# A change to a kernel

A Trainium2 kernel in raw Bass. Each change is traced through the code before it is run; then its result is given, and at the end why.

## The inputs

The reference program's inputs, by name, type and shape:

~~~text
x: float32 [6250, 64]
src: int32 [206250]
dst: int32 [206250]
edge_attr_16: float32 [206250, 16]
edge_attr_32: float32 [206250, 32]
L0_gnn_W1: float32 [80, 64]
L0_gnn_b1: float32 [64]
L0_gnn_Wres: float32 [64, 64]
L0_gnn_bres: float32 [64]
L1_gnn_Wq0: float32 [64, 64]
L1_gnn_bq0: float32 [64]
L1_gnn_Wk0: float32 [64, 64]
L1_gnn_bk0: float32 [64]
L1_gnn_Wv0: float32 [64, 64]
L1_gnn_bv0: float32 [64]
L1_gnn_We0: float32 [32, 64]
L1_gnn_Ws0: float32 [64, 64]
L1_gnn_bs0: float32 [64]
L1_gnn_Wq1: float32 [64, 64]
L1_gnn_bq1: float32 [64]
L1_gnn_Wk1: float32 [64, 64]
L1_gnn_bk1: float32 [64]
L1_gnn_Wv1: float32 [64, 64]
L1_gnn_bv1: float32 [64]
L1_gnn_We1: float32 [32, 64]
L1_gnn_Ws1: float32 [64, 64]
L1_gnn_bs1: float32 [64]
L1_gnn_Wq2: float32 [64, 64]
L1_gnn_bq2: float32 [64]
L1_gnn_Wk2: float32 [64, 64]
L1_gnn_bk2: float32 [64]
L1_gnn_Wv2: float32 [64, 64]
L1_gnn_bv2: float32 [64]
L1_gnn_We2: float32 [32, 64]
L1_gnn_Ws2: float32 [64, 64]
L1_gnn_bs2: float32 [64]
L1_gnn_prelu_a: float32 []
~~~

## The kernel

This version passes the check below. Parts that the changes do not touch are left out, as marked.

~~~python
import numpy as np
from contextlib import ExitStack
import concourse.bass as bass
from concourse import mybir
F32 = mybir.dt.float32
I32 = mybir.dt.int32
I16 = mybir.dt.int16
BF16 = mybir.dt.bfloat16
ALU = mybir.AluOpType
ACT = mybir.ActivationFunctionType
AX = mybir.AxisListType
BIG = 2.0 ** 99
EPS = 1e-5
T = 8
BE = 128 * T
BIAS = 6
W = 42
SL = 4
class Sizes:
    def __init__(self, n, e):
        self.n = n
        self.e = e
        self.blocks = -(-e // BE)
        self.blocks += self.blocks % 2
        self.tiles = -(-(n + 1 + W) // 128)
        self.nc = self.tiles * 128
        self.idle = n + 1
        self.peel = (self.blocks - 3) % 3
        self.smax = W + self.blocks + -(-(n + 1) // W) + 3 + 3
        assert self.idle + W <= self.nc and self.smax <= 512
class At:
    def __init__(self, i, c):
        self.i, self.c = i, c
    def __add__(self, d):
        return At(self.i, self.c + d)
    def __sub__(self, d):
        return At(self.i, self.c - d)
    @property
    def slot(self):
        return self.c % 3
    def times(self, k, add):
        return self.i * k + (self.c // 3 * k + add)
    def value(self):
        return self.i * 3 + self.c
def gnn_program(nc, z, a):
    ctx = ExitStack()
    with ctx:
        build(nc, z, a, ctx)
def build(nc, z, a, ctx):
    B, NCOL, NT, SM = z.blocks, z.nc, z.tiles, z.smax
    N = z.n
    def sb(name, shape, dt=F32):
        return ctx.enter_context(nc.sbuf_tensor(name, shape, dt))
    def pb(name, shape, dt=F32):
        return ctx.enter_context(nc.psum_tensor(name, shape, dt))
    def sem(name):
        return ctx.enter_context(nc.semaphore(name))
    XR = sb("XR", [128, NT, 64])
    WK = sb("WK", [128, NT, 64])
    hT = sb("hT", [65, NCOL])
    acc = sb("acc", [66, NCOL])
    SQ = sb("SQ", [128, NT, 64])
# ... lines 63 to 96 left out
    G = [Gall[:, 128 * T * u:128 * T * u + 128 * T].rearrange("p (j c) -> p j c", c=128) for u in range(3)]
# ... lines 98 to 103 left out
    O = [sb(f"O{u}", [128, T, W]) for u in range(3)]
    Ob = [sb(f"Ob{u}", [128, T, W], BF16) for u in range(3)]
# ... lines 106 to 108 left out
    vj = [sb(f"vj{u}", [128, T, 64]) for u in range(3)]
    vals = [sb(f"vals{u}", [128, T, 66]) for u in range(3)]
    al = [sb(f"al{u}", [128, 2 * T]) for u in range(3)]
    tb = [sb(f"tb{u}", [16, 128]) for u in range(3)]
# ... lines 113 to 115 left out
    cont = [sb(f"cont{u}", [128, 1]) for u in range(3)]
# ... lines 117 to 121 left out
    X = sb("X", [W, 2, T + 1])
# ... lines 123 to 126 left out
    fb = sb("fb", [W, 66])
    dd = sb("dd", [128, T, 2])
    pE = [pb(f"pE{u}", [128, T * 64]) for u in range(3)]
    pY = pb("pY", [128, 512])
# ... lines 131 to 138 left out
    def dram(name, shape, dt=F32):
        return nc.dram_tensor(name, shape, dt, kind="Internal").ap()
    PT = dram("PT", [NCOL, 192], BF16)
    D16 = dram("D16", [B, BE], I16)
    KV = [dram(f"KV{l}", [NCOL, 128]) for l in range(3)]
    QT = [dram(f"QT{l}", [NCOL, 192], BF16) for l in range(3)]
    def place(names):
        return {n: k + 1 for k, n in enumerate(names)}
    def row(v, m):
        return v.rearrange("(a m) -> a m", a=1) if m else v
# ... lines 149 to 155 left out
    NWL = 4 + T + 3 * (6 + 4 + 2) + 1
    W_ALL = 16 * NWL
    HB = B // 2
# ... lines 159 to 185 left out
    def scalar_setup(e):
        e.dma_start(fl[:, 0, :], a["dst_first"]).then_inc(s_fl, 16)
        e.dma_start(fl[:, 1, :], a["dst_last"]).then_inc(s_fl, 16)
    def pool_setup(e):
# ... lines 190 to 204 left out
        e.wait_ge(su_G, pSG["hone"])
        e.memset(acc[:, :], 0.0).then_inc(su_G, 1)
    def vector_setup(e):
        e.memset(bd16[:, :], 0.0).then_inc(su_V, 1)
# ... lines 209 to 301 left out
        for u in range(3):
            e.memset(flg[u][:, :], 0.0).then_inc(su_V, 1)
            e.memset(vals[u][:, :, 64:66], 1.0).then_inc(su_V, 1)
    def tensor_setup(e):
        e.wait_ge(su_V, pSV["step0"])
# ... lines 307 to 320 left out
    NG = -(-NT // 4)
    tiles_of = [min(4, NT - 4 * c) for c in range(NG)]
    PART = 4
# ... lines 324 to 327 left out
    def node_phase(name, kind, w, H, kv, qt):
# ... lines 329 to 389 left out
        pV, pP, pA, pG_ = place(oV), place(oP), place(oA), place(oG)
        def round_of(c):
            return next(n for n, r in enumerate(rounds) if c in r[0])
        def cells(c):
            return slice(4 * c, 4 * c + tiles_of[c])
        def cover(c, j):
            return slice(512 * c + 128 * j, 512 * c + 128 * j + 128)
# ... lines 397 to 416 left out
        def fold_P(e, c):
            ra = (pS, pG)[c % 2]
            if c >= 2:
                e.wait_ge(own["V"], pV["avg", c - 2])
            for j in range(tiles_of[c]):
                p = e.transpose(ra[:, rows * j:rows * j + rows], acc[0:rows, cover(c, j)], ident[0:rows, 0:rows])
            p.then_inc(own["P"], 1)
        def columns_P(e, c):
            if norm:
                e.wait_ge(own["V"], pV["nrm", round_of(c)])
            else:
                e.wait_ge(own["V"], pV[end_V, c])
            if c >= 2:
                e.wait_ge(own["A"], pA["col", c - 2])
            for j in range(tiles_of[c]):
                p = e.transpose(col_bank[c % 2][0:64, 128 * j:128 * j + 128], WK[:, 4 * c + j, :], ident[:, :])
            p.then_inc(own["P"], 1)
        def rows_P(e, c):
            e.wait_ge(own["A"], pA["col", c])
            if c >= 2:
                e.wait_ge(own["A"], pA["ev", c - 2])
            for j in range(tiles_of[c]):
                p = e.matmul(kv_bank[c % 2][:, 128 * j:128 * j + 128], hT[:, cover(c, j)], wn[:, w, 0:128],
                             start=True, stop=True)
            p.then_inc(own["P"], 1)
        def query_P(e, c):
            e.wait_ge(own["A"], pA["col", c])
            if c >= 2:
                e.wait_ge(own["A"], pA["sk", c - 2])
            for j in range(tiles_of[c]):
                p = e.matmul(q_bank[c % 2][:, 128 * j:128 * j + 128], hT[:, cover(c, j)], wn[:, w, 128:256],
                             start=True, stop=True)
            p.then_inc(own["P"], 1)
# ... lines 450 to 470 left out
        def columns_A(e, c):
            e.wait_ge(own["P"], pP["tr", c])
            e.activation(hT[0:64, 512 * c:512 * c + 128 * tiles_of[c]],
                         col_bank[c % 2][0:64, 0:128 * tiles_of[c]], func).then_inc(own["A"], 1)
        def rows_A(e, c):
            g, m = c % SL, tiles_of[c]
            if before_kv[c]:
                e.wait_ge(s_kv[g], before_kv[c])
            e.wait_ge(own["P"], pP["mm", c])
            e.activation(stg[:, g, 0:m, 0:128], kv_bank[c % 2][:, 0:128 * m].rearrange("p (t c) -> p t c", t=m),
                         ACT.Copy).then_inc(own["A"], 1)
        def query_A(e, c):
            g, m = c % SL, tiles_of[c]
            both = q_bank[c % 2][:, 0:128 * m].rearrange("p (t c) -> p t c", t=m)
            if c >= SL:
                e.wait_ge(own["V"], pV["lo", c - SL])
            e.wait_ge(own["P"], pP["qs", c])
            e.activation(stg[:, g, 0:m, 128:192], both[:, :, 0:64], ACT.Copy).then_inc(own["A"], 1)
            e.activation(SQ[:, cells(c), :], both[:, :, 64:128], ACT.Copy).then_inc(own["A"], 1)
            if before_qt[c]:
                e.wait_ge(s_qt[g], before_qt[c])
            e.wait_ge(own["A"], pA["qf", c])
            e.activation(stq[:, g, 0:m, 0:64], stg[:, g, 0:m, 128:192], ACT.Copy).then_inc(own["A"], 1)
        def sync(e):
            if kv is not None:
                for c in range(NG):
                    e.wait_ge(own["A"], pA["ev", c])
                    e.dma_start(kv[512 * c:512 * c + 128 * tiles_of[c], :].rearrange("(t p) c -> p t c", p=128),
                                stg[:, c % SL, 0:tiles_of[c], 0:128]).then_inc(s_kv[c % SL], 16)
            for c in range(NG):
                e.wait_ge(own["V"], pV["lo", c])
                e.dma_start(qt[512 * c:512 * c + 128 * tiles_of[c], :].rearrange("(t p) c -> p t c", p=128),
                            stq[:, c % SL, 0:tiles_of[c], :]).then_inc(s_qt[c % SL], 16)
        def pool(e):
            for c in range(NG):
                e.wait_ge(own["P"], pP["ftr", c])
                e.memset(acc[:, 512 * c:512 * c + 128 * tiles_of[c]], 0.0).then_inc(own["G"], 1)
        def vector(e, ready):
            for s, v in ready:
# ... lines 510 to 536 left out
            e.tensor_tensor(val, val, skip, ALU.add).then_inc(own["V"], 1)
            e.wait_ge(own["V"], pV["val", c])
            if kind == "mean":
                e.scalar_tensor_tensor(xr, val, 0.0, xr, ALU.max, ALU.add).then_inc(own["V"], 1)
            elif kind == "last":
                e.tensor_tensor(xr, xr, val, ALU.add).then_inc(own["V"], 1)
            else:
                e.tensor_scalar(skip, val, 0.0, pra[:, 0:1], ALU.min, ALU.mult).then_inc(own["V"], 1)
                e.wait_ge(own["V"], pV["neg", c])
                e.scalar_tensor_tensor(val, val, 0.0, skip, ALU.max, ALU.add).then_inc(own["V"], 1)
        def norm_V_ops(e, n, fo):
# ... lines 548 to 551 left out
            e.tensor_reduce(st[:, 0, ts], XR[:, ts, :], AX.X, ALU.add).then_inc(own["V"], 1)
            e.wait_ge(own["V"], pV["sum", n])
            e.tensor_scalar(st[:, 0, ts], st[:, 0, ts], 1.0 / 64, None, ALU.mult).then_inc(own["V"], 1)
            e.wait_ge(own["V"], pV["mean", n])
            e.tensor_tensor(WK[:, ts, :], XR[:, ts, :], wide[0], ALU.subtract).then_inc(own["V"], 1)
            e.wait_ge(own["V"], pV["cen", n])
            e.tensor_tensor(SQ[:, ts, :], WK[:, ts, :], WK[:, ts, :], ALU.mult).then_inc(own["V"], 1)
            e.wait_ge(own["V"], pV["sq", n])
            e.tensor_reduce(st[:, 1, ts], SQ[:, ts, :], AX.X, ALU.add).then_inc(own["V"], 1)
            e.wait_ge(own["V"], pV["ssq", n])
            e.tensor_scalar(st[:, 1, ts], st[:, 1, ts], 1.0 / 64, EPS, ALU.mult, ALU.add).then_inc(own["V"], 1)
            e.wait_ge(own["A"], pA["std", n])
            e.reciprocal(st[:, 3, ts], st[:, 2, ts]).then_inc(own["V"], 1)
            e.wait_ge(own["V"], pV["rstd", n])
            e.tensor_tensor(WK[:, ts, :], WK[:, ts, :], wide[3], ALU.mult).then_inc(own["V"], 1)
        def query_V(e, c):
            g, m4 = c % SL, tiles_of[c]
            hi, lo, mi = (stq[:, g, 0:m4, 64 * k:64 * k + 64] for k in range(3))
            rr = rq[:, g, 0:m4, :]
            e.wait_ge(own["A"], pA["hi", c])
            e.tensor_tensor(rr, stg[:, g, 0:m4, 128:192], hi, ALU.subtract).then_inc(own["V"], 1)
            e.wait_ge(own["V"], pV["rr", c])
            e.tensor_copy(mi, rr).then_inc(own["V"], 1)
            e.wait_ge(own["V"], pV["mi", c])
            e.tensor_tensor(lo, rr, mi, ALU.subtract).then_inc(own["V"], 1)
        done = {k: (own[k], len(o)) for k, o in zip("VPAG", (oV, oP, oA, oG))}
        part_end = [pV[end_V, c1 - 1] if folds else 0 for c0, c1 in parts]
        return dict(V=vector, P=tensor, A=scalar, G=pool, S=sync, done=done,
                    kv_tables=list(zip(s_kv, kv_stored)), q_tables=list(zip(s_qt, qt_stored)),
                    parts=[(own["V"], v) for v in part_end])
    spare = sem("spare")
    def edge_pass(name, kind, l, heads, qtab, kvtab, eat):
        H, C = heads, 64 // heads
        scale = 1.0 / float(np.sqrt(np.float32(C)))
        att = kind == "att"
        AR = 64 + H
        if att:
            order = {
                "V": ["B fhi", "B fm", "B flo", "B cr", "A kj", "A vj", "A prod", "A alpha", "B X", "B Mhi", "B Mm",
                      "B Mlo", "B df", "Z cont", "Z last", "A flag", "Z O", "B d1", "B d", "C facc", "C acc",
                      "A scan", "Z OT", "B vals"],
                "P": ["B Fb", "B Mn", "A q", "C agg3", "C agg7", "A aT", "B Me", "Z e"],
                "A": ["A tb", "B fb", "B fbw", "Z lb", "B w", "Z Ob"],
            }
        else:
            order = {
                "V": ["C acc", "Z O", "Z OT"],
                "P": ["A e", "B agg7", "A q"],
                "A": ["A relu"],
            }
        lead = {"Z": 2, "A": 1, "B": 0, "C": -1}
        prog = {k: sem(f"{name}_{k}") for k in "VPA"}
        s_i = [sem(f"{name}_i{u}") for u in range(3)]
        s_e = [sem(f"{name}_e{u}") for u in range(3)]
        s_l = [sem(f"{name}_l{u}") for u in range(3)]
        s_g = [sem(f"{name}_g{u}") for u in range(3)] if att else None
# ... lines 608 to 610 left out
        K = {k: len(order[k]) for k in order}
        NL = 6 if att else 1
        sums = [pG, pG, pG] if att else [pG, pQ, pY]
        def val(k, o, s):
            t4 = s + (BIAS - lead[stage[k][o]])
            return t4.times(3 * K[k], 0) + (t4.c % 3) * K[k] + pos[k][o] + 1
        def after(e, k, o, s):
            e.wait_ge(prog[k], val(k, o, s))
        def hold(e):
            e.sem_inc(spare, 1)
        def ge16(e, sems, per, s):
            e.wait_ge(sems[s.slot], s.times(16 * per, 16 * per))
        def v_O(e, s):
            u = s.slot
            ge16(e, s_i, 1, s)
            after(e, "P", "agg7", s - 3)
            return e.scalar_tensor_tensor(
                O[u][:, :, :], sdn[u][:, T:2 * T].unsqueeze(2).to_broadcast([128, T, W]),
                bf[:, bass.ds(s.value(), 1)],
                iof[:, 0:W].unsqueeze(1).to_broadcast([128, T, W]), ALU.subtract, ALU.is_equal)
        def v_OT(e, s):
            u = s.slot
            if att:
                ge16(e, s_l, NL, s)
            else:
                ge16(e, s_d, 1, s)
            after(e, "P", "Me" if att else "q", s - 3)
            return e.tensor_scalar(OTs[u][:, :, :].rearrange("p j m -> p (j m)"), db[u][:, :],
                                   bfp[:, bass.ds(s.value(), 1)], None, ALU.is_equal)
        def v_last(e, s):
            u = s.slot
            ge16(e, s_i, 1, s)
            return e.tensor_tensor(lm[u][:, :], sdn[u][:, T:2 * T], sdn[u][:, 2 * T:3 * T], ALU.not_equal)
        def v_cont(e, s):
            u, before = s.slot, (s - 1).slot
            if isinstance(s.i, int) and s.i == 0 and s.c == 0:
                return e.memset(cont[u][:, :], 0.0)
            ge16(e, s_i, 1, s - 1)
            return e.tensor_scalar(cont[u][:, :], sdn[before][:, 2 * T - 1:2 * T],
                                   bf[:, bass.ds(s.value(), 1)], None, ALU.is_equal)
        def v_kj(e, s):
            u = s.slot
            ge16(e, s_g, T, s)
            after(e, "P", "e", s)
            after(e, "V", "alpha", s - 1)
            return e.tensor_tensor(kj[:, :, :], G[u][:, :, 0:64],
                                   pE[u][:, :].rearrange("p (j c) -> p j c", c=64), ALU.add)
        def v_vj(e, s):
            u = s.slot
            return e.tensor_tensor(vj[u][:, :, :], G[u][:, :, 64:128],
                                   pE[u][:, :].rearrange("p (j c) -> p j c", c=64), ALU.add)
        def v_prod(e, s):
            after(e, "V", "kj", s)
            after(e, "P", "q", s)
            return e.tensor_tensor(kj[:, :, :], kj[:, :, :], pQ[:, :].rearrange("p (j c) -> p j c", c=64), ALU.mult)
        def v_alpha(e, s):
            u = s.slot
            after(e, "V", "prod", s)
            return e.tensor_reduce(al[u][:, 0:H * T].rearrange("p (h j) -> p j h", h=H),
                                   kj[:, :, :].rearrange("p j (h c) -> p j h c", h=H), AX.X, ALU.add)
        def v_flag(e, s):
            u = s.slot
            after(e, "A", "tb", s)
            return e.tensor_tensor(flg[u][0:H * T, 1:128], tb[u][0:H * T, 0:127], tb[u][0:H * T, 1:128],
                                   ALU.subtract)
        def v_scan(e, s):
            u = s.slot
            after(e, "V", "flag", s)
            after(e, "P", "aT", s)
            return e.tensor_tensor_scan(Fs[0:H * T, :], flg[u][0:H * T, :], pAT[0:H * T, :], -BIG, ALU.add, ALU.max)
        def masked(e, s, out):
            return e.tensor_tensor(out, pFb[:, 0:H * T].rearrange("p (h j) -> p j h", h=H),
                                   lm[s.slot][:, :].unsqueeze(2).to_broadcast([128, T, H]), ALU.mult)
        def v_fhi(e, s):
            after(e, "P", "Fb", s)
            after(e, "V", "last", s)
            after(e, "P", "Mn", s - 3)
            return masked(e, s, fw[s.slot][:, :, 0:H])
        def v_fm(e, s):
            return masked(e, s, fm[:, :, 0:H])
        def v_flo(e, s):
            u = s.slot
            after(e, "V", "fm", s)
            return e.tensor_tensor(fw[u][:, :, H:2 * H], fm[:, :, 0:H], fw[u][:, :, 0:H], ALU.subtract)
        pmn = pMn[:, 0:(T + 1) * 3 * H].rearrange("p (j h) -> p j h", h=3 * H)
        pme = pMe[:, 0:T * 3 * H].rearrange("p (j h) -> p j h", h=3 * H)
        def v_cr(e, s):
            u = s.slot
            after(e, "V", "cont", s)
            return e.tensor_scalar(cr[:, 0:3 * H], pme[:, T - 1, :], cont[u][:, 0:1], None, ALU.mult)
        def v_X(e, s):
            after(e, "P", "Mn", s)
            return e.tensor_reduce(X[:, 0:H, :], pmn.rearrange("p j (k h) -> p h j k", h=H), AX.X, ALU.add)
        def v_Mhi(e, s):
            after(e, "V", "X", s)
            return e.tensor_reduce(Mb[:, 0:H], X[:, 0:H, :], AX.X, ALU.max)
        def v_Mm(e, s):
            return e.tensor_reduce(Mm[:, 0:H], X[:, 0:H, :], AX.X, ALU.max)
        def v_Mlo(e, s):
            after(e, "V", "Mm", s)
            return e.tensor_tensor(Mb[:, H:2 * H], Mm[:, 0:H], Mb[:, 0:H], ALU.subtract)
        def v_df(e, s):
            after(e, "A", "fbw", s - 1)
            return e.tensor_tensor(df[:, 0:H], X[:, 0:H, T], Mm[:, 0:H], ALU.subtract)
        def v_d1(e, s):
            u = s.slot
            after(e, "P", "Me", s)
            return e.tensor_tensor(d1[:, :, 0:H], al[u][:, 0:H * T].rearrange("p (h j) -> p j h", h=H),
                                   pme[:, :, 0:H], ALU.subtract)
        def v_d(e, s):
            after(e, "V", "d1", s)
            return e.tensor_tensor(dd[:, :, 0:H], d1[:, :, 0:H], pme[:, :, H:2 * H], ALU.subtract)
        def v_vals(e, s):
            u = s.slot
            after(e, "A", "w", s)
            after(e, "V", "vj", s)
            return e.tensor_tensor(
                vals[u][:, :, 0:64].rearrange("p j (h c) -> p j h c", h=H),
                vj[u][:, :, :].rearrange("p j (h c) -> p j h c", h=H),
                vals[u][:, :, 64:64 + H].unsqueeze(3).to_broadcast([128, T, H, C]), ALU.mult)
        clipped = "the setup clips every entry of the table to this range"
        def base_at(e, s):
            return nc.values_load(tbl[0:1, bass.ds(s.value(), 1), 1], [e.engine], min_val=0, max_val=z.idle,
                                  skip_runtime_bounds_check_because=clipped)
        def block_of(e, s):
            return nc.values_load(tbl[0:1, bass.ds(s.value(), 1), 0], [e.engine], min_val=0, max_val=B - 1,
                                  skip_runtime_bounds_check_because=clipped)
        def place_of(e, s):
            _, (b, base) = nc.values_load_multi_w_load_instructions(
                tbl[0:1, bass.ds(s.value(), 1), :], [e.engine], min_val=0, max_val=z.idle,
                skip_runtime_bounds_check_because=clipped)
            return nc.s_assert_within(b, 0, B - 1, skip_runtime_bounds_check_because=clipped), base
        base_of = {}
        def v_facc(e, s):
            base_of[s.c] = base_at(e, s)
            after(e, "P", "agg7", s)
            after(e, "V", "acc", s - 1)
            c = acc[0:AR, bass.ds(base_of[s.c], 1)]
            return e.tensor_scalar(c, c, pFac[0:AR, :], None, ALU.mult)
        def v_acc(e, s):
            if att:
                after(e, "V", "facc", s)
            else:
                base_of[s.c] = base_at(e, s)
                after(e, "V", "acc", s - 1)
            after(e, "P", "agg7", s)
            c = acc[0:AR, bass.ds(base_of[s.c], W)]
            return e.tensor_tensor(c, c, sums[s.slot][0:AR, 0:W], ALU.add)
        def p_e0(e, s):
            u = s.slot
            ge16(e, s_e, 1, s)
            if att:
                after(e, "V", "vj", s - 3)
                return e.matmul(pE[u][:, 0:256], ea[u][:, 0:128], bd32[:, l, :], start=True, stop=True)
            after(e, "A", "relu", s - 3)
            return e.matmul(pE[u][:, :], ea[u][:, 0:128], bd16[:, :], start=True, stop=False)
        def p_e1(e, s):
            u = s.slot
            return e.matmul(pE[u][:, 256:512], ea[u][:, 128:256], bd32[:, l, :], start=True, stop=True)
        def p_OT(e, s, m):
            u = s.slot
            if m == 0:
                after(e, "A", "Ob", s)
                hold(e)
            return e.transpose(pOT[:, 128 * m:128 * m + 128], Ob[u][:, m, :, :].rearrange("p a b -> p (a b)"), idb[:, :])
        def p_q(e, s, j):
            u = s.slot
            if j == 0:
                after(e, "V", "OT", s)
                hold(e)
                if not att:
                    ge16(e, s_l, NL, s)
                    hold(e)
            out = pQ if att else pE[u]
            return e.matmul(out[:, 64 * j:64 * j + 64], OTs[u][:, j, :], qw[u][:, :],
                            start=att, stop=att or j == T - 1)
        def p_aT(e, s):
            u = s.slot
            after(e, "V", "alpha", s)
            hold(e)
            return e.transpose(pAT[0:H * T, :], al[u][:, 0:H * T], ident[:, :])
        def p_Fb(e, s):
            after(e, "V", "scan", s)
            hold(e)
            return e.transpose(pFb[:, 0:H * T], Fs[0:H * T, :], ident[0:H * T, 0:H * T])
        def p_Mc(e, s):
            after(e, "V", "X", s - 1)
            return e.matmul(pMn[:, 0:(T + 1) * 3 * H], onb[0:1, :], cb[0:1, H - 1, 0:(T + 1) * 3 * H],
                            start=True, stop=False)
        def p_Mn(e, s, j):
            u = s.slot
            if j == 0:
                after(e, "A", "Ob", s)
                hold(e)
                after(e, "V", "cr", s)
                hold(e)
            lhs = cmb[:, :] if j == T else Ob[u][:, j, :]
            rhs = cr[:, 0:3 * H] if j == T else fw[u][:, j, 0:3 * H]
            return e.matmul(pmn[:, j, :], lhs, rhs, start=False, stop=j == T)
        def p_Me(e, s, j):
            u = s.slot
            if j == 0:
                after(e, "V", "Mlo", s)
                hold(e)
            return e.matmul(pme[:, j, :], OTs[u][0:W, j, :], Mb[:, 0:3 * H],
                            start=True, stop=True)
        def p_agg(e, s, j):
            u = s.slot
            if j == 0:
                if att:
                    after(e, "V", "vals", s)
                    after(e, "V", "acc", s - 1)
                else:
                    after(e, "A", "relu", s)
                    after(e, "V", "acc", s - 3)
            return e.matmul(sums[u][0:AR, 0:W], vals[u][:, j, 0:AR], O[u][:, j, :], start=j == 0, stop=j == T - 1)
        def p_fac(e, s):
            after(e, "A", "fbw", s)
            after(e, "V", "acc", s - 1)
            return e.matmul(pFac[0:AR, :], fb[:, 0:AR], e0[0:W, :], start=True, stop=True)
        def a_tb(e, s):
            u = s.slot
            ge16(e, s_l, NL, s)
            after(e, "V", "flag", s - 3)
            return e.activation(tb[u][0:H * T, :], dr[u][0:H * T, :], ACT.Identity, scale=BIG)
        def a_lb(e, s):
            u = s.slot
            after(e, "V", "last", s)
            after(e, "P", "Mn", s - 3)
            return e.activation(fw[u][:, :, 2 * H:3 * H], lm[u][:, :].unsqueeze(2).to_broadcast([128, T, H]),
                                ACT.Copy, scale=BIG)
        def a_Ob(e, s):
            u = s.slot
            after(e, "V", "O", s)
            after(e, "P", "Mn", s - 3)
            return e.activation(Ob[u][:, :, :], O[u][:, :, :], ACT.Copy)
        def a_fb(e, s):
            after(e, "V", "df", s)
            after(e, "P", "agg3", s - 1)
            return e.activation(
                fb[:, 0:64].rearrange("p (h c) -> p h c", h=H),
                df[:, 0:H].unsqueeze(2).to_broadcast([W, H, C]), ACT.Exp, scale=scale)
        def a_fbw(e, s):
            return e.activation(fb[:, 64:64 + H], df[:, 0:H], ACT.Exp, scale=scale)
        def a_w(e, s):
            u = s.slot
            after(e, "V", "d", s)
            after(e, "P", "agg7", s - 3)
            return e.activation(vals[u][:, :, 64:64 + H], dd[:, :, 0:H], ACT.Exp, scale=scale)
        def a_relu(e, s):
            u = s.slot
            after(e, "P", "q", s)
            after(e, "P", "agg7", s - 3)
            return e.activation(vals[u][:, :, 0:64], pE[u][:, :].rearrange("p (j c) -> p j c", c=64), ACT.Relu)
        def missing(e, k, t, first, last):
            t4 = t + BIAS
            n, m = pos[k][first], pos[k][last] + 1
            e.wait_ge(prog[k], t4.times(3 * K[k], 0) + t4.c % 3 * K[k] + n)
            e.sem_inc(prog[k], m - n)
        def vector_step(e, t, on):
            pV = prog["V"]
            zt, at, bt, ct = t + 2, t + 1, t, t - 1
            if not att:
                if "C" in on:
                    v_acc(e, ct).then_inc(pV, 1)
                else:
                    missing(e, "V", t, "acc", "acc")
                if "Z" in on:
                    v_O(e, zt).then_inc(pV, 1)
                    v_OT(e, zt).then_inc(pV, 1)
                else:
                    missing(e, "V", t, "O", "OT")
                return
            if "B" in on:
                v_fhi(e, bt).then_inc(pV, 1)
                v_fm(e, bt).then_inc(pV, 1)
                v_flo(e, bt).then_inc(pV, 1)
                v_cr(e, bt).then_inc(pV, 1)
            else:
                missing(e, "V", t, "fhi", "cr")
# ... lines 891 to 895 left out
            else:
                missing(e, "V", t, "kj", "alpha")
            if "B" in on:
                v_X(e, bt).then_inc(pV, 1)
                v_Mhi(e, bt).then_inc(pV, 1)
                v_Mm(e, bt).then_inc(pV, 1)
                v_Mlo(e, bt).then_inc(pV, 1)
                v_df(e, bt).then_inc(pV, 1)
            else:
                missing(e, "V", t, "X", "df")
            if "Z" in on:
                v_cont(e, zt).then_inc(pV, 1)
                v_last(e, zt).then_inc(pV, 1)
            else:
                missing(e, "V", t, "cont", "last")
# ... lines 911 to 914 left out
            if "Z" in on:
                v_O(e, zt).then_inc(pV, 1)
            else:
                missing(e, "V", t, "O", "O")
            if "B" in on:
                v_d1(e, bt).then_inc(pV, 1)
                v_d(e, bt).then_inc(pV, 1)
            else:
                missing(e, "V", t, "d1", "d")
            if "C" in on:
                v_facc(e, ct).then_inc(pV, 1)
                v_acc(e, ct).then_inc(pV, 1)
            else:
                missing(e, "V", t, "facc", "acc")
            if "A" in on:
                v_scan(e, at).then_inc(pV, 1)
            else:
                missing(e, "V", t, "scan", "scan")
            if "Z" in on:
                v_OT(e, zt).then_inc(pV, 1)
            else:
                missing(e, "V", t, "OT", "OT")
            if "B" in on:
                v_vals(e, bt).then_inc(pV, 1)
            else:
                missing(e, "V", t, "vals", "vals")
        def tensor_step(e, t, on):
            pP = prog["P"]
            zt, at, bt, ct = t + 2, t + 1, t, t - 1
            if not att:
# ... lines 945 to 948 left out
                if "B" in on:
                    for j in range(T - 1):
                        p_agg(e, bt, j)
                    p_agg(e, bt, T - 1).then_inc(pP, 1)
                else:
                    missing(e, "P", t, "agg7", "agg7")
# ... lines 955 to 961 left out
            if "B" in on:
                p_Fb(e, bt).then_inc(pP, 1)
                p_Mc(e, bt)
                for j in range(T):
                    p_Mn(e, bt, j)
                p_Mn(e, bt, T).then_inc(pP, 1)
            else:
                missing(e, "P", t, "Fb", "Mn")
# ... lines 970 to 973 left out
            else:
                missing(e, "P", t, "q", "q")
            if "C" in on:
                p_fac(e, ct)
                for j in range(3):
                    p_agg(e, ct, j)
                p_agg(e, ct, 3).then_inc(pP, 1)
                for j in range(4, T - 1):
                    p_agg(e, ct, j)
                p_agg(e, ct, T - 1).then_inc(pP, 1)
            else:
                missing(e, "P", t, "agg3", "agg7")
# ... lines 986 to 989 left out
            if "B" in on:
                for j in range(T - 1):
                    p_Me(e, bt, j)
                p_Me(e, bt, T - 1).then_inc(pP, 1)
            else:
                missing(e, "P", t, "Me", "Me")
            if "Z" in on:
                p_e0(e, zt)
                p_e1(e, zt).then_inc(pP, 1)
            else:
                missing(e, "P", t, "e", "e")
        def scalar_step(e, t, on):
            pA = prog["A"]
            zt, at, bt = t + 2, t + 1, t
            if "A" in on:
                a_tb(e, at).then_inc(pA, 1)
            else:
                missing(e, "A", t, "tb", "tb")
            if "B" in on:
                a_fb(e, bt).then_inc(pA, 1)
                a_fbw(e, bt).then_inc(pA, 1)
            else:
                missing(e, "A", t, "fb", "fbw")
            if "Z" in on:
                a_lb(e, zt).then_inc(pA, 1)
            else:
                missing(e, "A", t, "lb", "lb")
            if "B" in on:
                a_w(e, bt).then_inc(pA, 1)
            else:
                missing(e, "A", t, "w", "w")
            if "Z" in on:
                a_Ob(e, zt).then_inc(pA, 1)
            else:
                missing(e, "A", t, "Ob", "Ob")
        def scalar_mean(e, begin):
            for s, v in begin:
                e.wait_ge(s, v)
            e.sem_inc(prog["A"], (BIAS - 2) * K["A"])
            n = count_of(e)
            missing(e, "A", At(0, -2), "relu", "relu")
            for c in range(3):
                load_db(e, At(0, c), block_of(e, At(0, c)))
            for c in range(3, 3 + z.peel):
                load_db(e, At(0, c), block_of(e, At(0, c)))
                a_relu(e, At(0, c - 3)).then_inc(prog["A"], 1)
            with e.Fori(0, n) as i:
                for c in range(3 + z.peel, 6 + z.peel):
                    load_db(e, At(i, c), block_of(e, At(i, c)))
                    a_relu(e, At(i, c - 3)).then_inc(prog["A"], 1)
            for c in range(z.peel, 3 + z.peel):
                a_relu(e, At(n, c)).then_inc(prog["A"], 1)
            missing(e, "A", At(n, 2 + z.peel), "relu", "relu")
            missing(e, "A", At(n, 3 + z.peel), "relu", "relu")
            e.wait_ge(prog["A"], val_end("A", n))
            hold(e)
        def count_of(e):
            return e.value_load(ntr[0:1, 0:1], min_val=1, max_val=(SM - 3 - z.peel) // 3)
        def val_end(k, n):
            return n * (3 * K[k]) + (BIAS + 4 + z.peel) * K[k]
# ... lines 1050 to 1052 left out
            e.sem_inc(prog["V"], (BIAS - 2) * K["V"])
# ... lines 1054 to 1070 left out
            e.sem_inc(prog["P"], (BIAS - 2) * K["P"])
            n = count_of(e)
            tensor_step(e, At(0, -2), "Z")
# ... lines 1074 to 1085 left out
        def scalar(e, begin):
            for s, v in begin:
                e.wait_ge(s, v)
            e.sem_inc(prog["A"], (BIAS - 2) * K["A"])
# ... lines 1090 to 1102 left out
            hold(e)
        def fresh(s):
            return isinstance(s.i, int) and s.c < 3
        def load_ids(e, s, b=None):
            u = s.slot
            b = block_of(e, s) if b is None else b
            if att and not fresh(s):
                after(e, "V", "cont", s - 2)
                hold(e)
                ge16(e, s_g, T, s - 3)
            elif not fresh(s):
                after(e, "V", "O", s - 3)
                hold(e)
            e.dma_start(sdn[u][:, :], a["sdn"][bass.ds(b, 1)].rearrange("a p c -> (a p) c")).then_inc(s_i[u], 16)
        def load_ea(e, s, b):
            u = s.slot
            if not fresh(s):
                after(e, "P", "e", s - 3)
                if not att:
                    hold(e)
            e.dma_start(ea[u][:, 0:eat.shape[2]], eat[bass.ds(b, 1)].rearrange("a p c -> (a p) c")).then_inc(s_e[u], 16)
        def load_db(e, s, b):
            u = s.slot
            if not fresh(s):
                after(e, "V", "OT", s - 3)
                hold(e)
            e.dma_start(db[u][:, :], D16[bass.ds(b, 1), :].to_broadcast([128, T * 128])).then_inc((s_l if att else s_d)[u], 16)
        def load_rows(e, s, b, base):
            u = s.slot
            after(e, "P", "q", s - 3)
            if not att:
                hold(e)
            if att:
                for k in range(3):
                    e.dma_start(qw[u][W * k:W * k + W, :],
                                qtab[bass.ds(base, W), 64 * k:64 * k + 64]).then_inc(s_l[u], 16)
            else:
                e.dma_start(qw[u][0:3 * W, :],
                            qtab[bass.ds(base, W), :].rearrange("n (k c) -> (n k) c", k=3)).then_inc(s_l[u], 16)
            if att:
                after(e, "A", "tb", s - 3)
                hold(e)
                for h in range(2):
                    e.dma_start(dr[u][T * h:T * h + T, :],
                                a["dr"][bass.ds(b, 1)].rearrange("a p c -> (a p) c")).then_inc(s_l[u], 16)
        first_places = {}
        def sync_edges(e, begin):
# ... lines 1150 to 1162 left out
        def sync_step(e, s):
            b, base = place_of(e, s)
            if att:
                load_ids(e, s, b)
                load_ea(e, s, b)
                load_db(e, s, b)
            else:
                load_ea(e, s, b)
            load_rows(e, s, b, base)
        def sync(e, ready):
            n = count_of(e)
            for s, v in ready:
                e.wait_ge(s, v)
            for c in range(3):
                load_rows(e, At(0, c), *first_places[c])
            for c in range(3, 3 + z.peel):
                sync_step(e, At(0, c))
            with e.Fori(0, n) as i:
                for c in range(3 + z.peel, 6 + z.peel):
                    sync_step(e, At(i, c))
        def pool_step(e, s):
            b = block_of(e, s)
            load_ids(e, s, b)
        def pool_ids(e, begin, ready):
            for s, v in begin:
                e.wait_ge(s, v)
            n = count_of(e)
            for c in range(3 + z.peel):
                pool_step(e, At(0, c))
            with e.Fori(0, n) as i:
                for c in range(3 + z.peel, 6 + z.peel):
                    pool_step(e, At(i, c))
        def gathers(e, s):
            u = s.slot
            ge16(e, s_i, 1, s)
            hold(e)
            if not fresh(s):
                after(e, "V", "vj", s - 3)
                hold(e)
            for j in range(T):
                e.indirect_dma_start(G[u][:, j, :], None, kvtab,
                                     bass.IndirectOffsetOnAxis(ap=sdn[u][:, j:j + 1], axis=0)).then_inc(s_g[u], 16)
        def pool(e, begin, ready):
            n = count_of(e)
            for s, v in ready:
                e.wait_ge(s, v)
            for c in range(3 + z.peel):
                gathers(e, At(0, c))
            with e.Fori(0, n) as i:
                for c in range(3 + z.peel, 6 + z.peel):
                    gathers(e, At(i, c))
        return dict(V=vector, P=tensor, A=scalar if att else scalar_mean, S=sync, E=sync_edges, G=pool if att else pool_ids)
# ... lines 1215 to 1218 left out
    for l in range(3):
        H = 2 if l < 2 else 1
# ... lines 1221 to 1225 left out
    before = [mean_end, att_end[0], att_end[1]]
# ... lines 1227 to 1253 left out
    def _(e):
        pool_setup(e)
        mean_pass["G"](e, [tables_in], [(s_dn, 16)])
        mean_end["G"](e)
        for l in range(3):
            att_pass[l]["G"](e, [], before[l]["kv_tables"] + [tables_in])
            att_end[l]["G"](e)
    @block.scalar
    def _(e):
        scalar_setup(e)
        first["A"](e, [])
        mean_pass["A"](e, [tables_in, (s_dn, 16)])
        mean_end["A"](e, [])
        for l in range(3):
            att_pass[l]["A"](e, [(Mb_V, l + 1)])
            att_end[l]["A"](e, [])
# ... lines 1270 to 1284 left out
    def _(e):
        tensor_setup(e)
        first["P"](e, [(su_G, pSG["hone"]), (s_w, W_ALL)])
        mean_pass["P"](e, [(s_w, W_ALL), first["done"]["V"], first["done"]["A"], (su_V, len(pSV))])
        mean_end["P"](e, [(fold_V, 1)])
        for l in range(3):
            att_pass[l]["P"](e, [(Mb_V, l + 1), before[l]["done"]["A"], before[l]["done"]["V"]])
            att_end[l]["P"](e, [(fold_V, l + 2)])
# ... lines 1293 to 1320 left out
def arrays_of(inputs, z):
    out = layout(*(np.asarray(inputs[k]) for k in ("x", "src", "dst", "edge_attr_16", "edge_attr_32")), z)
    for k in ("W1", "b1", "Wres", "bres"):
        out[k] = np.asarray(inputs["L0_gnn_" + k])
    for l in range(3):
        for k in ("Wq", "bq", "Wk", "bk", "Wv", "bv", "We", "Ws", "bs"):
            out[f"{k}{l}"] = np.asarray(inputs[f"L1_gnn_{k}{l}"])
    out["prelu"] = np.asarray(inputs["L1_gnn_prelu_a"]).reshape(1)
    return out
def kernel(**inputs):
    import concourse.bacc as bacc
    from concourse.bass_utils import run_bass_kernel_spmd
    z = Sizes(inputs["x"].shape[0], inputs["src"].shape[0])
    arrays = arrays_of(inputs, z)
    nc = bacc.Bacc("TRN2", target_bir_lowering=False, num_devices=1)
    a = {k: nc.dram_tensor(f"in_{k}", v.shape, mybir.dt.from_np(v.dtype), kind="ExternalInput").ap()
         for k, v in arrays.items()}
    a["out"] = nc.dram_tensor("out_0", (z.n, 64), F32, kind="ExternalOutput").ap()
    gnn_program(nc, z, a)
    r = run_bass_kernel_spmd(nc, [{f"in_{k}": v for k, v in arrays.items()}], core_ids=[0])
    return r.results[0]["out_0"]
~~~

## The check

Each version is built for the chip and then run in the instruction-level simulator with its race detector on. The run must end, and the outputs must be finite and agree with the reference within bounds. A version can fail by a data race, a semaphore race, a deadlock, NaN or inf, wrong values, a read of memory that it has not written, or a refusal by the build. The simulator fills memory that was never written with NaN and refuses most reads of bytes that still belong to an earlier tile.

## Change 1, to the kernel above

~~~diff
--- before.py
+++ after.py
@@ -591,7 +591,7 @@
                       "B Mlo", "B df", "Z cont", "Z last", "A flag", "Z O", "B d1", "B d", "C facc", "C acc",
                       "A scan", "Z OT", "B vals"],
                 "P": ["B Fb", "B Mn", "A q", "C agg3", "C agg7", "A aT", "B Me", "Z e"],
-                "A": ["A tb", "B fb", "B fbw", "Z lb", "B w", "Z Ob"],
+                "A": ["A tb", "B fb", "B fbw", "B w", "Z lb", "Z Ob"],
             }
         else:
             order = {
@@ -616,14 +616,18 @@
             return t4.times(3 * K[k], 0) + (t4.c % 3) * K[k] + pos[k][o] + 1
         def after(e, k, o, s):
             e.wait_ge(prog[k], val(k, o, s))
+        def opening(s):
+            return isinstance(s.i, int) and s.c <= 1
         def hold(e):
             e.sem_inc(spare, 1)
         def ge16(e, sems, per, s):
             e.wait_ge(sems[s.slot], s.times(16 * per, 16 * per))
         def v_O(e, s):
             u = s.slot
-            ge16(e, s_i, 1, s)
-            after(e, "P", "agg7", s - 3)
+            if att:
+                after(e, "P", "agg7", s - 3)
+            else:
+                ge16(e, s_i, 1, s)
             return e.scalar_tensor_tensor(
                 O[u][:, :, :], sdn[u][:, T:2 * T].unsqueeze(2).to_broadcast([128, T, W]),
                 bf[:, bass.ds(s.value(), 1)],
@@ -634,7 +638,6 @@
                 ge16(e, s_l, NL, s)
             else:
                 ge16(e, s_d, 1, s)
-            after(e, "P", "Me" if att else "q", s - 3)
             return e.tensor_scalar(OTs[u][:, :, :].rearrange("p j m -> p (j m)"), db[u][:, :],
                                    bfp[:, bass.ds(s.value(), 1)], None, ALU.is_equal)
         def v_last(e, s):
@@ -645,14 +648,13 @@
             u, before = s.slot, (s - 1).slot
             if isinstance(s.i, int) and s.i == 0 and s.c == 0:
                 return e.memset(cont[u][:, :], 0.0)
-            ge16(e, s_i, 1, s - 1)
             return e.tensor_scalar(cont[u][:, :], sdn[before][:, 2 * T - 1:2 * T],
                                    bf[:, bass.ds(s.value(), 1)], None, ALU.is_equal)
         def v_kj(e, s):
             u = s.slot
             ge16(e, s_g, T, s)
-            after(e, "P", "e", s)
-            after(e, "V", "alpha", s - 1)
+            if opening(s):
+                after(e, "P", "e", s)
             return e.tensor_tensor(kj[:, :, :], G[u][:, :, 0:64],
                                    pE[u][:, :].rearrange("p (j c) -> p j c", c=64), ALU.add)
         def v_vj(e, s):
@@ -675,16 +677,15 @@
                                    ALU.subtract)
         def v_scan(e, s):
             u = s.slot
-            after(e, "V", "flag", s)
-            after(e, "P", "aT", s)
+            if opening(s):
+                after(e, "V", "flag", s)
+                after(e, "P", "aT", s)
             return e.tensor_tensor_scan(Fs[0:H * T, :], flg[u][0:H * T, :], pAT[0:H * T, :], -BIG, ALU.add, ALU.max)
         def masked(e, s, out):
             return e.tensor_tensor(out, pFb[:, 0:H * T].rearrange("p (h j) -> p j h", h=H),
                                    lm[s.slot][:, :].unsqueeze(2).to_broadcast([128, T, H]), ALU.mult)
         def v_fhi(e, s):
             after(e, "P", "Fb", s)
-            after(e, "V", "last", s)
-            after(e, "P", "Mn", s - 3)
             return masked(e, s, fw[s.slot][:, :, 0:H])
         def v_fm(e, s):
             return masked(e, s, fm[:, :, 0:H])
@@ -696,10 +697,8 @@
         pme = pMe[:, 0:T * 3 * H].rearrange("p (j h) -> p j h", h=3 * H)
         def v_cr(e, s):
             u = s.slot
-            after(e, "V", "cont", s)
             return e.tensor_scalar(cr[:, 0:3 * H], pme[:, T - 1, :], cont[u][:, 0:1], None, ALU.mult)
         def v_X(e, s):
-            after(e, "P", "Mn", s)
             return e.tensor_reduce(X[:, 0:H, :], pmn.rearrange("p j (k h) -> p h j k", h=H), AX.X, ALU.add)
         def v_Mhi(e, s):
             after(e, "V", "X", s)
@@ -710,7 +709,6 @@
             after(e, "V", "Mm", s)
             return e.tensor_tensor(Mb[:, H:2 * H], Mm[:, 0:H], Mb[:, 0:H], ALU.subtract)
         def v_df(e, s):
-            after(e, "A", "fbw", s - 1)
             return e.tensor_tensor(df[:, 0:H], X[:, 0:H, T], Mm[:, 0:H], ALU.subtract)
         def v_d1(e, s):
             u = s.slot
@@ -723,7 +721,6 @@
         def v_vals(e, s):
             u = s.slot
             after(e, "A", "w", s)
-            after(e, "V", "vj", s)
             return e.tensor_tensor(
                 vals[u][:, :, 0:64].rearrange("p j (h c) -> p j h c", h=H),
                 vj[u][:, :, :].rearrange("p j (h c) -> p j h c", h=H),
@@ -743,8 +740,6 @@
         base_of = {}
         def v_facc(e, s):
             base_of[s.c] = base_at(e, s)
-            after(e, "P", "agg7", s)
-            after(e, "V", "acc", s - 1)
             c = acc[0:AR, bass.ds(base_of[s.c], 1)]
             return e.tensor_scalar(c, c, pFac[0:AR, :], None, ALU.mult)
         def v_acc(e, s):
@@ -753,16 +748,14 @@
             else:
                 base_of[s.c] = base_at(e, s)
                 after(e, "V", "acc", s - 1)
-            after(e, "P", "agg7", s)
+                after(e, "P", "agg7", s)
             c = acc[0:AR, bass.ds(base_of[s.c], W)]
             return e.tensor_tensor(c, c, sums[s.slot][0:AR, 0:W], ALU.add)
         def p_e0(e, s):
             u = s.slot
             ge16(e, s_e, 1, s)
             if att:
-                after(e, "V", "vj", s - 3)
                 return e.matmul(pE[u][:, 0:256], ea[u][:, 0:128], bd32[:, l, :], start=True, stop=True)
-            after(e, "A", "relu", s - 3)
             return e.matmul(pE[u][:, :], ea[u][:, 0:128], bd16[:, :], start=True, stop=False)
         def p_e1(e, s):
             u = s.slot
@@ -775,12 +768,14 @@
             return e.transpose(pOT[:, 128 * m:128 * m + 128], Ob[u][:, m, :, :].rearrange("p a b -> p (a b)"), idb[:, :])
         def p_q(e, s, j):
             u = s.slot
-            if j == 0:
+            if j == 0 and att and opening(s):
                 after(e, "V", "OT", s)
                 hold(e)
-                if not att:
-                    ge16(e, s_l, NL, s)
-                    hold(e)
+            if j == 0 and not att:
+                after(e, "V", "OT", s)
+                hold(e)
+                ge16(e, s_l, NL, s)
+                hold(e)
             out = pQ if att else pE[u]
             return e.matmul(out[:, 64 * j:64 * j + 64], OTs[u][:, j, :], qw[u][:, :],
                             start=att, stop=att or j == T - 1)
@@ -794,14 +789,11 @@
             hold(e)
             return e.transpose(pFb[:, 0:H * T], Fs[0:H * T, :], ident[0:H * T, 0:H * T])
         def p_Mc(e, s):
-            after(e, "V", "X", s - 1)
             return e.matmul(pMn[:, 0:(T + 1) * 3 * H], onb[0:1, :], cb[0:1, H - 1, 0:(T + 1) * 3 * H],
                             start=True, stop=False)
         def p_Mn(e, s, j):
             u = s.slot
             if j == 0:
-                after(e, "A", "Ob", s)
-                hold(e)
                 after(e, "V", "cr", s)
                 hold(e)
             lhs = cmb[:, :] if j == T else Ob[u][:, j, :]
@@ -816,33 +808,21 @@
                             start=True, stop=True)
         def p_agg(e, s, j):
             u = s.slot
-            if j == 0:
-                if att:
-                    after(e, "V", "vals", s)
-                    after(e, "V", "acc", s - 1)
-                else:
-                    after(e, "A", "relu", s)
-                    after(e, "V", "acc", s - 3)
+            if j == 0 and not att:
+                after(e, "A", "relu", s)
             return e.matmul(sums[u][0:AR, 0:W], vals[u][:, j, 0:AR], O[u][:, j, :], start=j == 0, stop=j == T - 1)
         def p_fac(e, s):
-            after(e, "A", "fbw", s)
-            after(e, "V", "acc", s - 1)
             return e.matmul(pFac[0:AR, :], fb[:, 0:AR], e0[0:W, :], start=True, stop=True)
         def a_tb(e, s):
             u = s.slot
             ge16(e, s_l, NL, s)
-            after(e, "V", "flag", s - 3)
             return e.activation(tb[u][0:H * T, :], dr[u][0:H * T, :], ACT.Identity, scale=BIG)
         def a_lb(e, s):
             u = s.slot
-            after(e, "V", "last", s)
-            after(e, "P", "Mn", s - 3)
             return e.activation(fw[u][:, :, 2 * H:3 * H], lm[u][:, :].unsqueeze(2).to_broadcast([128, T, H]),
                                 ACT.Copy, scale=BIG)
         def a_Ob(e, s):
             u = s.slot
-            after(e, "V", "O", s)
-            after(e, "P", "Mn", s - 3)
             return e.activation(Ob[u][:, :, :], O[u][:, :, :], ACT.Copy)
         def a_fb(e, s):
             after(e, "V", "df", s)
@@ -855,12 +835,10 @@
         def a_w(e, s):
             u = s.slot
             after(e, "V", "d", s)
-            after(e, "P", "agg7", s - 3)
             return e.activation(vals[u][:, :, 64:64 + H], dd[:, :, 0:H], ACT.Exp, scale=scale)
         def a_relu(e, s):
             u = s.slot
             after(e, "P", "q", s)
-            after(e, "P", "agg7", s - 3)
             return e.activation(vals[u][:, :, 0:64], pE[u][:, :].rearrange("p (j c) -> p j c", c=64), ACT.Relu)
         def missing(e, k, t, first, last):
             t4 = t + BIAS
@@ -922,6 +900,10 @@
             else:
                 missing(e, "V", t, "d1", "d")
             if "C" in on:
+                if "Z" not in on:
+                    after(e, "P", "agg7", ct)
+                if "B" not in on:
+                    after(e, "V", "acc", ct - 1)
                 v_facc(e, ct).then_inc(pV, 1)
                 v_acc(e, ct).then_inc(pV, 1)
             else:
@@ -974,6 +956,8 @@
             else:
                 missing(e, "P", t, "q", "q")
             if "C" in on:
+                if "B" not in on:
+                    after(e, "V", "vals", ct)
                 p_fac(e, ct)
                 for j in range(3):
                     p_agg(e, ct, j)
@@ -1010,18 +994,17 @@
                 a_fbw(e, bt).then_inc(pA, 1)
             else:
                 missing(e, "A", t, "fb", "fbw")
-            if "Z" in on:
-                a_lb(e, zt).then_inc(pA, 1)
-            else:
-                missing(e, "A", t, "lb", "lb")
             if "B" in on:
                 a_w(e, bt).then_inc(pA, 1)
             else:
                 missing(e, "A", t, "w", "w")
             if "Z" in on:
+                if "B" not in on:
+                    after(e, "V", "O", zt)
+                a_lb(e, zt).then_inc(pA, 1)
                 a_Ob(e, zt).then_inc(pA, 1)
             else:
-                missing(e, "A", t, "Ob", "Ob")
+                missing(e, "A", t, "lb", "Ob")
         def scalar_mean(e, begin):
             for s, v in begin:
                 e.wait_ge(s, v)
@@ -1107,30 +1090,28 @@
             u = s.slot
             b = block_of(e, s) if b is None else b
             if att and not fresh(s):
-                after(e, "V", "cont", s - 2)
+                after(e, "V", "flag", s - 3)
                 hold(e)
-                ge16(e, s_g, T, s - 3)
             elif not fresh(s):
                 after(e, "V", "O", s - 3)
                 hold(e)
             e.dma_start(sdn[u][:, :], a["sdn"][bass.ds(b, 1)].rearrange("a p c -> (a p) c")).then_inc(s_i[u], 16)
         def load_ea(e, s, b):
             u = s.slot
-            if not fresh(s):
+            if not att and not fresh(s):
                 after(e, "P", "e", s - 3)
-                if not att:
-                    hold(e)
+                hold(e)
             e.dma_start(ea[u][:, 0:eat.shape[2]], eat[bass.ds(b, 1)].rearrange("a p c -> (a p) c")).then_inc(s_e[u], 16)
         def load_db(e, s, b):
             u = s.slot
-            if not fresh(s):
+            if not att and not fresh(s):
                 after(e, "V", "OT", s - 3)
                 hold(e)
             e.dma_start(db[u][:, :], D16[bass.ds(b, 1), :].to_broadcast([128, T * 128])).then_inc((s_l if att else s_d)[u], 16)
         def load_rows(e, s, b, base):
             u = s.slot
-            after(e, "P", "q", s - 3)
             if not att:
+                after(e, "P", "q", s - 3)
                 hold(e)
             if att:
                 for k in range(3):
@@ -1140,8 +1121,6 @@
                 e.dma_start(qw[u][0:3 * W, :],
                             qtab[bass.ds(base, W), :].rearrange("n (k c) -> (n k) c", k=3)).then_inc(s_l[u], 16)
             if att:
-                after(e, "A", "tb", s - 3)
-                hold(e)
                 for h in range(2):
                     e.dma_start(dr[u][T * h:T * h + T, :],
                                 a["dr"][bass.ds(b, 1)].rearrange("a p c -> (a p) c")).then_inc(s_l[u], 16)
~~~

### Trace

1. Hunks in order.
- `order["A"]`: `w` moves before `lb`; positions on `prog["A"]`.
- `opening(s)`: true for static `s.i` with `s.c <= 1`.
- `v_O`: att keeps only `agg7(s-3)`, mean keeps only `s_i` (`sdn`, `O`).
- `v_OT`: drops `Me`/`q(s-3)` (`OTs`).
- `v_cont`: drops `s_i(s-1)`.
- `v_kj`: `e(s)` only when opening; drops `alpha(s-1)` (`pE`, `kj`).
- `v_scan`: `flag`, `aT` only when opening (`flg`, `pAT`).
- `v_fhi`, `v_cr`: drop `last`, `Mn(s-3)`, `cont` (`lm`, `fw`, `cont`).
- `v_X`: drops `Mn(s)` (`pMn`).
- `v_df`, `v_vals`: drop `fbw(s-1)`, `vj(s)`.
- `v_facc`, `v_acc`: `agg7`/`acc` waits dropped for att (`acc`, `pFac`, `pG`).
- `p_e0`: drops `vj`/`relu(s-3)` (`pE`).
- `p_q`: att waits on `OT` only when opening.
- `p_Mc`, `p_Mn`: drop `X(s-1)`, `Ob(s)`.
- `p_agg`, `p_fac`: att waits dropped; mean drops `acc(s-3)`.
- `a_tb`, `a_lb`, `a_Ob`, `a_w`, `a_relu`: waits dropped.
- `vector_step`, `tensor_step`, `scalar_step`: edge-step waits added; scalar reordered.
- `load_ids`: att waits `flag(s-3)`; `load_ea`, `load_db`, `load_rows` lose their att waits.

Parts of `vector_step`, `tensor_step`, `vector`, `tensor`, `scalar` and `sync_edges` are left out; step contents below come from the `order` table.

2. Schedule. In step t the stages work on Z = t+2, A = t+1, B = t, C = t-1.
- V: fhi fm flo cr | kj vj prod alpha | X Mhi Mm Mlo df | cont last | flag | O | d1 d | facc acc | scan | OT | vals.
- P: Fb Mn | q | agg3 agg7 | aT | Me | e.
- A: tb | fb fbw w | lb Ob.

K["A"] stays 6, the emission order matches the new table, and `missing(... "lb", "Ob")` covers positions 4 and 5. Counts agree.

3. `v_X(t)` reads `pmn`, written by `p_Mc(t)` and `p_Mn(t, 0..8)`. Does a wait before X in V's step t reach P's `Mn(t)`? `v_prod(t+1)` keeps `after(e, "P", "q", s)`. With K["P"] = 8 and t = 0: `Mn(0)` has t4 = 6, value 48+1+1 = 50. `q(1)` has t4 = 1+6-1 = 6, value 48+2+1 = 51. Since 51 > 50, and the Trainium skill, TensorE: Matmul & The Clock Gate, states that matmuls complete in program order, X is covered when A is on. A middle trip, t = 10: 130 against 131, also covered.

4. The last trips. The added `if "Z" not in on` shows tail steps with stages switched off. For last block L: Z ends at t = L-2, A at t = L-1, B at t = L, C at t = L+1. At t = L, stage A has no block, so kj..alpha become `missing(e, "V", t, "kj", "alpha")`. That line waits only on `prog["V"]` reaching `cr`, then increments.

V's stream at t = L: `fhi` waits on `Fb(L)`; `flo` waits on `fm`; `cr`; the missing wait on V; then `v_X(L)` with no wait. On P, `p_Mn(L, 0)` waits `after(e, "V", "cr", s)`. So the completion of `cr(L)` releases both sides at once: nine matmuls writing `pmn[:, j, :]` and the `tensor_reduce` reading `pmn`. The highest P value V has seen is `Fb(L)`, one below `Mn(L)`. The diff adds tail waits only in the C block, after X. Nothing orders this PSUM read with the writes. The Trainium skill, PSUM — Partial Sum Buffer, states that such a same-bank overlap is a collision with wrong data. This is a race in the tail of the first attention pass, whatever the schedule.

5. Earlier candidates: the mean pass runs first. V step t: acc(t-1), O(t+2), OT(t+2). P step t: e(t+1), agg7(t), q(t+1).
- `O(t+2)` overwrites what `agg7(t-1)` read; `acc(t-1)` waits for exactly that. Opening steps use fresh slots.
- `OT(t+2)` against `q(t-1)`, P step t-2: below `agg7(t-1)`, closed.
- `p_e0(s)` against `relu(s-3)`: `agg(s-3)` waited on it two P steps earlier.
- `agg(t)` into `sums[u]` against `acc(t-3)`, V step t-2: `q(t)` in P step t-1 waited on `OT(t)`, V step t-2, which follows `acc`. These sit on the in-order V queue with counted increments.
- `relu(s)` against `agg7(s-3)`: it waits on `q(s)`, P step s-1, later than step s-3.

The mean pass holds.

6. Attention opening, steps -2 "Z", -1 Z and A, 0 Z, A and B.
- `v_O(s)`: `v_last(s)` waits on `s_i` earlier in the same step. `v_cont(s)` reads `sdn` of s-1, awaited by `last(s-1)`.
- `v_kj(1)` at step 0 is opening. `kj(2)` at step 1 needs `e(2)`, the last item of P step 0; `fhi(1)` waits on `Fb(1)` of P step 1.
- `kj` against `alpha(s-1)`: `flo` waits on `fm` of a later V step.
- `scan(t+1)`: `d1(t)` waits on `Me(t)`, after `aT(t+1)`; `d` waits on `d1`, after `flag`. At t = -1, s = 0 is opening. At t = L-1, B is on.
- `p_q(t+1)` needs `OT(t+1)` from V step t-1; `Mn(t)` waited on `cr(t)`. At t = -1 the opening wait serves.
- `p_e0(t+2)` against `vj(t-1)`: `Me(t)` waited on `Mlo(t)`; fresh before that.

7. The V–A–P chains.
- `p_Mn(t)` reads `Ob(t)` and `lb(t)`, A step t-2. V's `vals(t-1)` waited on `w(t-1)`, A step t-1, and `cr(t)` follows. For t = 0 there is no `vals(-1)`, but `flag(0)` at step -1 waited on `tb(0)`, after `Ob(0)`. Closed.
- `p_fac(t-1)` needs `fbw(t-1)`, and `p_agg(t-1)` needs `vals(t-1)`: both lie before `cr(t)`. At t = L+1 the added `vals` wait serves.
- `a_lb`, `a_Ob(t+2)`: `w(t)` waited on `d(t)`, after `last` and `O`; `d1(t)` waited on `Me(t)`, past `Mn(t-1)`. The opening steps use the added `O` wait.
- `a_w(t)` against `agg7(t-3)`, `v_df` against `fbw(t-1)`, `a_tb` against `flag(s-3)`: carried by the same `d` and `w` waits.
- `facc(t-1)`: `O(t+2)` waits on `agg7(t-1)`; the tail has the added wait. `p_Mc(t)` against `X(t-1)`: `Fb(t)` waits on `scan(t)`, later in V step t-1.

8. Loads. `load_ids(s)` waits on `flag(s-3)`, V step s-4. Earlier in that step come `kj(s-3)` (waited on `s_g` for the gathers reading `sdn`), `prod(s-3)` (waited on `q(s-3)`, reader of `qw`) and `cont(s-2)`. `flag(s-3)` waited on `tb(s-3)`, reader of `dr`. `OT(s-3)` and `O(s-3)` belong to step s-5, and `e(s-3)` precedes `q(s-3)` on P. For s < 3, `load_rows` writes fresh slots; ordering against the previous pass rests on waits that are partly left out. Closed for `sync_step`.

9. Weighing. The mean pass, the opening and the steady state close through implied waits. The one open place is `v_X` at t = L, where its only cover, the `q` wait in `v_prod`, is absent. The race detector should meet it at the tail of attention layer 0, before any wrong value reaches an output. A residual chance lies in the omitted tail code. Forecast: a data race on `pMn`.

Verdict before the run: it fails with a data race (chance of passing: 6 in 100).

### Result

The version failed with a data race.

~~~text
PsumBankConflict: PSUM bank conflict (core 0): DVE READ(pY) and the earlier PE WRITE(pY) both use PSUM bank 3, partitions 0-31, and nothing orders them: the earlier instruction is PE instruction #11586 and engine DVE is only synchronized with PE instructions through #11585.
Prior Instruction I-8295 :  PE Matmult out=[dt.float32@pY_set:[[512, 42], [1, 54]]] in=[dt.bfloat16@cb_set+54:[[108, 1], [1, 54]], dt.bfloat16@onb_set:[[42, 1], [1, 42]]] start_tensor_calc=True stop_tensor_calc=False tile_size=(32, 64) tile_position=(0, 0) 
Current Instruction I-5039 : DVE TensorReduce out=[dt.float32@X_set:[[18, 42], [1, 18]]] in=[dt.float32@pY_set:[[512, 42], [1, 2], [6, 9], [2, 3]]] op=AluOpType.add axis=AxisListType.X  update:S[a0_V]++1
~~~

## Trying a fix

Step 4 found this fault. PE #11586, the write of 54 columns from `cb`, is `p_Mc` with `H` = 2. #11585 is `Fb`, the last PE instruction that `v_X` is ordered behind. `update:S[a0_V]++1` marks attention layer 0. Without stage A, `v_X` needs its `Mn` wait again.

~~~diff
--- before.py
+++ after.py
@@ -875,4 +875,6 @@
                 missing(e, "V", t, "kj", "alpha")
             if "B" in on:
+                if "A" not in on:
+                    after(e, "P", "Mn", bt)
                 v_X(e, bt).then_inc(pV, 1)
                 v_Mhi(e, bt).then_inc(pV, 1)
~~~

The wait puts `v_X` behind all nine `p_Mn` matmuls and `p_Mc` where `v_prod` is absent. `Mn` depends only on `cr` and earlier work, so no cycle forms, and no position or increment changes. The later tail steps have covers: `Me` before `d1`, `w` before `vals`, and the added `agg7`, `acc` and `vals` waits. The remaining risk is a hidden fault after this point, in the last step or at the start of layers 1 and 2, whose code is partly left out. Chance of passing: 85 in 100.

The patched version passed the check.

The pass confirms that the patched version is clean in the simulator; it was not run on a chip. The patch cures the fault with one wait, and the rest of the change stays. It gives up only the unsafe overlap of `v_X` with the matmuls where A is off. The printed code shows no second place to mend. Reading `a0_V` as attention layer 0 guesses at a left-out naming line, and reading `pY_set` as the tensor behind `pMn` rests on the left-out lines after `pY`.

## Why change 1 failed

Two engines on one PSUM bank and quadrant need a semaphore between them, a rule that the Trainium skill, PSUM — Partial Sum Buffer, states. An implied wait supplies that order only in the steps where its own stage runs. Before the change, `after(e, "P", "Mn", s)` in `v_X` protected the read in every step, the last B step included.

A chip would be harmed (not run): completion of `cr` releases `p_Mn` and `v_X` together, so the reduce can read unfinished sums or collide.

The trace in hindsight. Step 4 decided it, by the right cause. It stressed the nine `p_Mn` matmuls; the message names `p_Mc`, which step 3 had listed as a writer. The values 50, 51, 130 and 131 in step 3 recount correctly.

Steps 2 to 4 rested on left-out lines: `pos`, the A blocks of `vector_step` and `tensor_step`, and the tail's `on` sets. Step 8 rested on waits that are partly left out. The result settles step 9's doubt: the omitted tail code holds no covering wait. With one wait added, the patched version passes, and the simulator reports nothing at the places closed in steps 5 to 8.

To carry over. When a wait in a staged pipeline is dropped because another stage's wait implies it, list the opening and closing steps where that stage is switched off, and find for each the highest producer count the consumer has actually awaited.
